# A change to a kernel

A Trainium2 kernel in raw Bass. Each change is traced through the code before it is run; then its result is given, and at the end why.

## The inputs

The reference program's inputs, by name, type and shape:

~~~text
r_dense_features: float32 [2048, 128]
ids: int32 [2048, 26]
tbl_0: float32 [125000, 128]
tbl_1: float32 [1000, 128]
tbl_2: float32 [1250, 128]
tbl_3: float32 [1250, 128]
tbl_4: float32 [12500, 128]
tbl_5: float32 [1250, 128]
tbl_6: float32 [12500, 128]
tbl_7: float32 [1000, 128]
tbl_8: float32 [12500, 128]
tbl_9: float32 [12500, 128]
tbl_10: float32 [1000, 128]
tbl_11: float32 [12500, 128]
tbl_12: float32 [1250, 128]
tbl_13: float32 [12500, 128]
tbl_14: float32 [12500, 128]
tbl_15: float32 [12500, 128]
tbl_16: float32 [1250, 128]
tbl_17: float32 [1000, 128]
tbl_18: float32 [1250, 128]
tbl_19: float32 [1250, 128]
tbl_20: float32 [1000, 128]
tbl_21: float32 [1250, 128]
tbl_22: float32 [1000, 128]
tbl_23: float32 [1250, 128]
tbl_24: float32 [1250, 128]
tbl_25: float32 [1250, 128]
W_top1: float32 [607, 512]
b_top1: float32 [512]
W_top2: float32 [512, 256]
b_top2: float32 [256]
W_top3: float32 [256, 1]
~~~

## The kernel

This version passes the check below.

~~~python
from contextlib import ExitStack
import numpy as np
import concourse.bass as bass
from concourse import mybir
F32 = mybir.dt.float32
I32 = mybir.dt.int32
ALU = mybir.AluOpType
ACT = mybir.ActivationFunctionType
BATCH = 2048
D = 128
NF = 26
NV = NF + 1
SLOT = 32
P = 128
TILES = BATCH // P
PAIRS_OF_TILES = TILES // 2
H1, H2 = 512, 256
M1, M2 = H1 // P, H2 // P
SHIFTS = NV // 2
NPAIR = NV * SHIFTS
KT = 3
ROWS = NV // KT
KP = ROWS * SHIFTS
WIDE = NV + SHIFTS
GROUP = 4
NG = (NV + GROUP - 1) // GROUP
GROUPS = [list(range(g * GROUP, min(g * GROUP + GROUP, NV))) for g in range(NG)]
GATHERS = [sum(v < NF for v in vs) for vs in GROUPS]
TBANKS = 3
GRAM_BANKS = 2
QUADS = 4
PER_QUAD = P // QUADS
PER_BANK = PER_QUAD // GRAM_BANKS
def pair_rows():
    rows = []
    for i in range(NV):
        for t in range(1, SHIFTS + 1):
            a, b = sorted((i, (i + t) % NV))
            if b == NF:
                rows.append(D + a)
            else:
                rows.append(D + NF + a * NF - a * (a + 1) // 2 + b - a - 1)
    return rows
def build(nc, dense, ids, tables, w1_pairs, w1_dense, b1, w2, b2, w3, out):
    with ExitStack() as ctx:
        def sb(name, shape, dt=F32):
            return ctx.enter_context(nc.sbuf_tensor(name, shape, dt))
        def sem(name):
            return ctx.enter_context(nc.semaphore(name))
        ident = sb("ident", [P, P])
        w1p = sb("w1p", [KP, KT, H1])
        w1d = sb("w1d", [D, 2, H1])
        w1x = sb("w1x", [D, H1])
        w2s = sb("w2s", [P, M1, H2])
        w3s = sb("w3s", [P, M2])
        b1s = sb("b1s", [P, M1])
        b2s = sb("b2s", [P, M2])
        idx = [sb(f"idx{q}", [P, NF], I32) for q in range(2)]
        rows = [sb(f"rows{q}", [P, NV, D]) for q in range(2)]
        emb = [sb(f"emb{q}", [D, P, SLOT]) for q in range(2)]
        xT = [sb(f"xT{q}", [D, P]) for q in range(2)]
        gram = sb("gram", [P, SLOT, WIDE])
        packed = sb("packed", [P, NPAIR])
        feat = sb("feat", [KP, KT, P])
        h1 = sb("h1", [P, M1, P])
        h2 = sb("h2", [P, M2, P])
        y_sb = sb("y_sb", [1, P])
        psT = [ctx.enter_context(nc.psum_tensor(f"psT{b}", [P, GROUP, P], F32)) for b in range(TBANKS)]
        psG = ctx.enter_context(nc.psum_tensor("psG", [P, GRAM_BANKS, 512], F32))
        psF = ctx.enter_context(nc.psum_tensor("psF", [P, 4, P], F32))
        psH1 = ctx.enter_context(nc.psum_tensor("psH1", [P, M1, P], F32))
        psH2 = ctx.enter_context(nc.psum_tensor("psH2", [P, 4, P], F32))
        psY = psH2[0:1, M2, :]
        consts_loaded = sem("consts_loaded")
        ident_zeroed = sem("ident_zeroed")
        ident_ready = sem("ident_ready")
        pads_zeroed = sem("pads_zeroed")
        w1x_ready = sem("w1x_ready")
        ids_loaded = [sem(f"ids_loaded{q}") for q in range(2)]
        dense_loaded = [sem(f"dense_loaded{q}") for q in range(2)]
        gathered = [[sem(f"gathered{q}_{g}") for g in range(NG)] for q in range(2)]
        transposed = sem("transposed")
        emb_by_act = sem("emb_by_act")
        emb_by_dve = sem("emb_by_dve")
        gram_done = sem("gram_done")
        gram_turned = sem("gram_turned")
        packed_ready = sem("packed_ready")
        feat_turned = sem("feat_turned")
        feat_ready = sem("feat_ready")
        l1_done = sem("l1_done")
        h1_ready = sem("h1_ready")
        l2_done = sem("l2_done")
        h2_ready = sem("h2_ready")
        l3_done = sem("l3_done")
        y_copied = sem("y_copied")
        y_stored = sem("y_stored")
        N_CONSTS = 6
        def moved(pair, n):
            return (emb_by_dve if n % 2 else emb_by_act), NG * pair + (n // 2 + 1)
        def bank_before(pair, n):
            if n >= TBANKS:
                return pair, n - TBANKS
            return pair - 1, max(m for m in range(2 * NG) if m % TBANKS == n)
        def before(pair, q):
            return (pair, 0) if q else (pair - 1, 1)
        block = ctx.enter_context(nc.Block())
        @block.sync
        def _(sp):
            def load(pair, q, fresh):
                if not fresh:
                    sp.wait_ge(transposed, 2 * NG * pair + (NG * q - NG))
                at = bass.ds((2 * pair + q) * P, P)
                sp.dma_start(idx[q][:, :], ids[at, :]).then_inc(ids_loaded[q], 16)
                sp.dma_start(rows[q][:, NF, :], dense[at, :]).then_inc(dense_loaded[q], 16)
            load(0, 0, True)
            load(0, 1, True)
            with sp.Fori(1, PAIRS_OF_TILES) as pair:
                load(pair, 0, False)
                load(pair, 1, False)
        @block.gpsimd
        def _(pool):
            nc.gpsimd.memset(ident[:, :], 0.0).then_inc(ident_zeroed, 1)
            pool.wait_ge(ident_zeroed, 1)
            nc.gpsimd.affine_select(out=ident[:, :], in_=ident[:, :], compare_op=ALU.not_equal, fill=1.0,
                                    base=0, pattern=[[-1, P]], channel_multiplier=1).then_inc(ident_ready, 1)
            freed = pool.alloc_register("freed")
            def gather(pair, q, fresh):
                pool.wait_ge(ids_loaded[q], 16 * pair + 16)
                for g, vectors in enumerate(GROUPS):
                    if not fresh:
                        pool.wait_ge(transposed, freed)
                        pool.reg_add(freed, freed, 1)
                    for v in vectors:
                        if v < NF:
                            pool.indirect_dma_start(
                                out=rows[q][:, v, :], out_offset=None, in_=tables[v],
                                in_offset=bass.IndirectOffsetOnAxis(ap=idx[q][:, v:v + 1], axis=0),
                            ).then_inc(gathered[q][g], 16)
            gather(0, 0, True)
            gather(0, 1, True)
            pool.reg_mov(freed, 1)
            with pool.Fori(1, PAIRS_OF_TILES) as pair:
                gather(pair, 0, False)
                gather(pair, 1, False)
        def move_group(eng, copy, pair, q, g, fresh):
            n = NG * q + g
            eng.wait_ge(transposed, 2 * NG * pair + (n + 1))
            if not fresh:
                eng.wait_ge(gram_done, 2 * pair + (q - 1))
                if g == NG - 1:
                    eng.wait_ge(l1_done, 2 * pair + (q - 1))
            vectors = GROUPS[g]
            last = copy(emb[q][:, :, vectors[0]:vectors[-1] + 1],
                        psT[n % TBANKS][:, 0:len(vectors), :].rearrange("d v b -> d b v"))
            if g == NG - 1:
                last = copy(xT[q][:, :], psT[n % TBANKS][:, NF - vectors[0], :])
            return last
        @block.scalar
        def _(act):
            act.dma_start(w1p[:, :, :], w1_pairs).then_inc(consts_loaded, 16)
            act.dma_start(w1d[:, :, :], w1_dense).then_inc(consts_loaded, 16)
            act.dma_start(b1s[:, :], b1).then_inc(consts_loaded, 16)
            act.dma_start(w2s[:, :, :], w2).then_inc(consts_loaded, 16)
            act.dma_start(b2s[:, :], b2).then_inc(consts_loaded, 16)
            act.dma_start(w3s[:, :], w3).then_inc(consts_loaded, 16)
            def move(pair, q, fresh):
                for g in range(NG):
                    if (NG * q + g) % 2 == 0:
                        move_group(act, nc.scalar.copy, pair, q, g, fresh).then_inc(emb_by_act, 1)
            def head(pair, q, fresh):
                act.wait_ge(l1_done, 2 * pair + (q + 1))
                act.wait_ge(l2_done, 2 * pair + q)
                for m in range(M1):
                    nc.scalar.activation(h1[:, m, :], psH1[:, m, :], ACT.Relu,
                                         bias=b1s[:, m:m + 1]).then_inc(h1_ready, 1)
                act.wait_ge(l2_done, 2 * pair + (q + 1))
                act.wait_ge(l3_done, 2 * pair + q)
                for m in range(M2):
                    nc.scalar.activation(h2[:, m, :], psH2[:, m, :], ACT.Relu,
                                         bias=b2s[:, m:m + 1]).then_inc(h2_ready, 1)
                act.wait_ge(l3_done, 2 * pair + (q + 1))
                if not fresh:
                    act.wait_ge(y_stored, 32 * pair + 16 * q)
                nc.scalar.copy(y_sb[:, :], psY).then_inc(y_copied, 1)
                act.wait_ge(y_copied, 2 * pair + (q + 1))
                act.dma_start(out[:, bass.ds((2 * pair + q) * P, P)], y_sb[:, :]).then_inc(y_stored, 16)
            move(0, 0, True)
            act.wait_ge(consts_loaded, 16 * N_CONSTS)
            move(0, 1, True)
            head(0, 0, True)
            with act.Fori(1, PAIRS_OF_TILES) as pair:
                move(pair, 0, False)
                head(pair - 1, 1, False)
                move(pair, 1, False)
                head(pair, 0, False)
            head(PAIRS_OF_TILES - 1, 1, False)
            act.wait_ge(y_stored, 16 * TILES)
        @block.vector
        def _(dve):
            for q in range(2):
                nc.vector.memset(emb[q][:, :, NV:SLOT], 0.0).then_inc(pads_zeroed, 1)
            dve.wait_ge(consts_loaded, 16 * N_CONSTS)
            nc.vector.tensor_tensor(w1x[:, :], w1d[:, 0, :], w1d[:, 1, :], ALU.add).then_inc(w1x_ready, 1)
            def move(pair, q, gs, fresh):
                for g in gs:
                    if (NG * q + g) % 2 == 1:
                        move_group(dve, nc.vector.tensor_copy, pair, q, g, fresh).then_inc(emb_by_dve, 1)
            def take_features(pair, q):
                dve.wait_ge(feat_turned, 2 * pair + (q + 1))
                dve.wait_ge(l1_done, 2 * pair + q)
                nc.vector.tensor_copy(feat[:, :, :], psF[0:KP, 0:KT, :]).then_inc(feat_ready, 1)
            def turn_gram(pair, q):
                dve.wait_ge(gram_done, 2 * pair + (q + 1))
                dve.wait_ge(packed_ready, 2 * pair + q)
                for lo, n in ((0, NV), (NV, SHIFTS)):
                    src = psG[:, :, 0:PER_BANK * NV].rearrange("p k (g j) -> p j k g", j=NV)[:, 0:n, :, :]
                    dst = gram[:, :, lo:lo + n].rearrange("p i j -> p j i")
                    nc.vector.transpose(dst, src).then_inc(gram_turned, 1)
                dve.wait_ge(gram_turned, 4 * pair + (2 * q + 2))
                dve.wait_ge(feat_turned, 2 * pair + q)
                src = gram[:, :, :].rearrange("p i j -> p (i j)")[:, 1:NV * (WIDE + 1) + 1]
                src = src.rearrange("p (i j) -> p i j", j=WIDE + 1)[:, :, 0:SHIFTS]
                dst = packed[:, :].rearrange("p (i t) -> p i t", t=SHIFTS)
                nc.vector.tensor_copy(dst, src).then_inc(packed_ready, 1)
            move(0, 0, range(NG), True)
            turn_gram(0, 0)
            def step(pair, q, fresh):
                move(pair, q, range(0, 4), fresh)
                take_features(*before(pair, q))
                move(pair, q, range(4, NG), fresh)
                turn_gram(pair, q)
            step(0, 1, True)
            with dve.Fori(1, PAIRS_OF_TILES) as pair:
                step(pair, 0, False)
                step(pair, 1, False)
            take_features(PAIRS_OF_TILES - 1, 1)
        @block.tensor
        def _(pe):
            def turn_rows(pair, q, gs, fresh):
                for g in gs:
                    n = NG * q + g
                    if GATHERS[g]:
                        pe.wait_ge(gathered[q][g], (16 * GATHERS[g]) * pair + 16 * GATHERS[g])
                    if NF in GROUPS[g]:
                        pe.wait_ge(dense_loaded[q], 16 * pair + 16)
                    if not fresh or n >= TBANKS:
                        pe.wait_ge(*moved(*bank_before(pair, n)))
                    for k, v in enumerate(GROUPS[g]):
                        last = nc.tensor.transpose(psT[n % TBANKS][:, k, :], rows[q][:, v, :], ident[:, :])
                    last.then_inc(transposed, 1)
            def products(pair, q, bank):
                if bank == 0:
                    pe.wait_ge(*moved(pair, NG * q + NG - 1))
                    pe.wait_ge(*moved(pair, NG * q + NG - 2))
                    pe.wait_ge(gram_turned, 4 * pair + 2 * q)
                for g in range(PER_BANK):
                    for c in range(QUADS):
                        b = c * PER_QUAD + bank * PER_BANK + g
                        last = nc.tensor.matmul(
                            psG[c * SLOT:(c + 1) * SLOT, bank, g * NV:(g + 1) * NV],
                            emb[q][:, b, :], emb[q][:, b, 0:NV], start=True, stop=True)
                if bank == GRAM_BANKS - 1:
                    last.then_inc(gram_done, 1)
            def turn_features(pair, q):
                pe.wait_ge(packed_ready, 2 * pair + (q + 1))
                pe.wait_ge(feat_ready, 2 * pair + q)
                for k in range(KT):
                    last = nc.tensor.transpose(psF[0:KP, k, :], packed[:, k * KP:(k + 1) * KP], ident[:, :])
                last.then_inc(feat_turned, 1)
            def layer1(pair, q):
                pe.wait_ge(feat_ready, 2 * pair + (q + 1))
                pe.wait_ge(h1_ready, (2 * M1) * pair + M1 * q)
                for m in range(M1):
                    cols = slice(m * P, (m + 1) * P)
                    nc.tensor.matmul(psH1[:, m, :], w1x[:, cols], xT[q][:, :], start=True, stop=False)
                    for k in range(KT):
                        last = nc.tensor.matmul(psH1[:, m, :], w1p[:, k, cols], feat[:, k, :],
                                                start=False, stop=(k == KT - 1))
                last.then_inc(l1_done, 1)
            def layer2(pair, q):
                pe.wait_ge(h1_ready, (2 * M1) * pair + (M1 * q + M1))
                pe.wait_ge(y_copied, 2 * pair + q)
                for m in range(M2):
                    for k in range(M1):
                        last = nc.tensor.matmul(psH2[:, m, :], w2s[:, k, m * P:(m + 1) * P], h1[:, k, :],
                                                start=(k == 0), stop=(k == M1 - 1))
                last.then_inc(l2_done, 1)
            def layer3(pair, q):
                pe.wait_ge(h2_ready, (2 * M2) * pair + (M2 * q + M2))
                for k in range(M2):
                    last = nc.tensor.matmul(psY, w3s[:, k:k + 1], h2[:, k, :],
                                            start=(k == 0), stop=(k == M2 - 1))
                last.then_inc(l3_done, 1)
            pe.wait_ge(ident_ready, 1)
            turn_rows(0, 0, range(NG), True)
            pe.wait_ge(pads_zeroed, 2)
            products(0, 0, 0)
            products(0, 0, 1)
            pe.wait_ge(consts_loaded, 16 * N_CONSTS)
            pe.wait_ge(w1x_ready, 1)
            def step(pair, q, fresh):
                done = before(pair, q)
                turn_rows(pair, q, range(0, 4), fresh)
                turn_features(*done)
                turn_rows(pair, q, range(4, NG), fresh)
                layer1(*done)
                products(pair, q, 0)
                layer2(*done)
                products(pair, q, 1)
                layer3(*done)
            step(0, 1, True)
            with pe.Fori(1, PAIRS_OF_TILES) as pair:
                step(pair, 0, False)
                step(pair, 1, False)
            final = (PAIRS_OF_TILES - 1, 1)
            turn_features(*final)
            layer1(*final)
            layer2(*final)
            layer3(*final)
def kernel(**inputs):
    from concourse import bacc
    from concourse.bass_utils import run_bass_kernel_spmd
    w1 = np.asarray(inputs["W_top1"])
    w2 = np.asarray(inputs["W_top2"])
    w3 = np.asarray(inputs["W_top3"])
    arrays = {
        "dense": np.asarray(inputs["r_dense_features"]),
        "ids": np.asarray(inputs["ids"]),
        "w1_pairs": w1[pair_rows()].reshape(KT, KP, H1).transpose(1, 0, 2),
        "w1_dense": np.stack([w1[:D], w1[-D:]], axis=1),
        "b1": np.asarray(inputs["b_top1"]).reshape(M1, P).T,
        "w2": w2.reshape(M1, P, H2).transpose(1, 0, 2),
        "b2": np.asarray(inputs["b_top2"]).reshape(M2, P).T,
        "w3": w3.reshape(M2, P).T,
    }
    for f in range(NF):
        arrays[f"tbl_{f}"] = np.asarray(inputs[f"tbl_{f}"])
    arrays = {k: np.ascontiguousarray(v) for k, v in arrays.items()}
    nc = bacc.Bacc("TRN2", target_bir_lowering=False, num_devices=1)
    arg = {k: nc.dram_tensor(k, v.shape, mybir.dt.from_np(v.dtype), kind="ExternalInput").ap()
           for k, v in arrays.items()}
    out = nc.dram_tensor("y", [1, BATCH], F32, kind="ExternalOutput").ap()
    build(nc, arg["dense"], arg["ids"], [arg[f"tbl_{f}"] for f in range(NF)], arg["w1_pairs"],
          arg["w1_dense"], arg["b1"], arg["w2"], arg["b2"], arg["w3"], out)
    r = run_bass_kernel_spmd(nc, [arrays], core_ids=[0])
    return r.results[0]["y"].reshape(BATCH, 1)
~~~

## The check

Each version is built for the chip and then run in the instruction-level simulator with its race detector on. The run must end, and the outputs must be finite and agree with the reference within bounds. A version can fail by a data race, a semaphore race, a deadlock, NaN or inf, wrong values, a read of memory that it has not written, or a refusal by the build. The simulator fills memory that was never written with NaN and refuses most reads of bytes that still belong to an earlier tile. The race detector takes semaphore waits and drains, with what follows from them, as order. Queue order serves between TensorE's matmuls and transposes, except in the row-tile case below; on another engine it does not order a compute instruction's write after an earlier compute instruction's read, whatever the distance. It also counts as data races, when nothing orders them, two engines on one PSUM bank and 32-partition quadrant, reads included; two matmuls from different row tiles of one tiling mode into one bank and quadrant; and two Pool instructions in which different Q7 cores both read or both write the same 16 partitions, the cores being counted from each operand's start partition. A wait on an engine's compute instruction covers its earlier compute instructions. Most reads of SBUF or PSUM bytes last written under another tensor's name are refused, padding included.

## Change 1, to the kernel above

~~~diff
--- before.py
+++ after.py
@@ -3,13 +3,24 @@
 import concourse.bass as bass
 from concourse import mybir
 F32 = mybir.dt.float32
+F32R = mybir.dt.float32r
+F16 = mybir.dt.float16
 I32 = mybir.dt.int32
 ALU = mybir.AluOpType
 ACT = mybir.ActivationFunctionType
 BATCH = 2048
 D = 128
 NF = 26
+VOCAB = [125000, 1000, 1250, 1250, 12500, 1250, 12500, 1000, 12500, 12500, 1000, 12500, 1250,
+         12500, 12500, 12500, 1250, 1000, 1250, 1250, 1000, 1250, 1000, 1250, 1250, 1250]
+PICKED = [f for f in range(NF) if VOCAB[f] == min(VOCAB)]
+NP = len(PICKED)
+CH = 8
+KR = min(VOCAB) // CH
+GATHERED = [f for f in range(NF) if f not in PICKED]
 NV = NF + 1
+VECTORS = [NF] + GATHERED + PICKED
+NR = 1 + len(GATHERED)
 SLOT = 32
 P = 128
 TILES = BATCH // P
@@ -23,10 +34,19 @@
 KP = ROWS * SHIFTS
 WIDE = NV + SHIFTS
 GROUP = 4
-NG = (NV + GROUP - 1) // GROUP
-GROUPS = [list(range(g * GROUP, min(g * GROUP + GROUP, NV))) for g in range(NG)]
-GATHERS = [sum(v < NF for v in vs) for vs in GROUPS]
+NG = (NR + GROUP - 1) // GROUP
+GROUPS = [list(range(g * GROUP, min(g * GROUP + GROUP, NR))) for g in range(NG)]
+GATHERS = [sum(s > 0 for s in slots) for slots in GROUPS]
+LOOKS = NP // 2
 TBANKS = 3
+PASSAGE = ([x for k in range(LOOKS) for x in (("look", 0, k), ("turn", 0, k))]
+           + [("turn", 0, g) for g in range(LOOKS, NG)] + [("turn", 1, g) for g in range(NG)])
+MOVER = [x[0] == "look" or (x[1] == 0 and x[2] % 2 == 1 and x[2] >= LOOKS) or (x[1] == 1 and x[2] % 2 == 0)
+         for x in PASSAGE]
+assert len(PASSAGE) % TBANKS == 0
+EARLY = [[0, 1, 2, 3], [9, 10, 11]]
+LATE = [[4, 5, 6, 7, 8], [12, 13, 14]]
+HALVES = [range(0, NP // 2), range(NP // 2, NP)]
 GRAM_BANKS = 2
 QUADS = 4
 PER_QUAD = P // QUADS
@@ -35,13 +55,13 @@
     rows = []
     for i in range(NV):
         for t in range(1, SHIFTS + 1):
-            a, b = sorted((i, (i + t) % NV))
+            a, b = sorted((VECTORS[i], VECTORS[(i + t) % NV]))
             if b == NF:
                 rows.append(D + a)
             else:
                 rows.append(D + NF + a * NF - a * (a + 1) // 2 + b - a - 1)
     return rows
-def build(nc, dense, ids, tables, w1_pairs, w1_dense, b1, w2, b2, w3, out):
+def build(nc, dense, ids, ids_picked, tables, w1_pairs, w1_dense, b1, w2, b2, w3, out):
     with ExitStack() as ctx:
         def sb(name, shape, dt=F32):
             return ctx.enter_context(nc.sbuf_tensor(name, shape, dt))
@@ -56,9 +76,18 @@
         b1s = sb("b1s", [P, M1])
         b2s = sb("b2s", [P, M2])
         idx = [sb(f"idx{q}", [P, NF], I32) for q in range(2)]
-        rows = [sb(f"rows{q}", [P, NV, D]) for q in range(2)]
+        rows = [sb(f"rows{q}", [P, NR, D]) for q in range(2)]
         emb = [sb(f"emb{q}", [D, P, SLOT]) for q in range(2)]
         xT = [sb(f"xT{q}", [D, P]) for q in range(2)]
+        raw = [sb(f"raw{j}", [KR, CH, D]) for j in range(2)]
+        high = [sb(f"high{f}", [KR, CH, D], F32R) for f in range(NP)]
+        low = [sb(f"low{f}", [KR, CH, D], F32R) for f in range(NP)]
+        row_i = sb("row_i", [KR, CH], I32)
+        row_f = sb("row_f", [KR, CH])
+        ids_int = sb("ids_int", [P, PAIRS_OF_TILES * 2 * NP], I32)
+        ids_col = sb("ids_col", [P, 2, NP], F16)
+        ident_h = sb("ident_h", [P, P], F16)
+        hot = [sb(f"hot{f}", [KR, CH, 2 * P], F32R) for f in range(NP)]
         gram = sb("gram", [P, SLOT, WIDE])
         packed = sb("packed", [P, NPAIR])
         feat = sb("feat", [KP, KT, P])
@@ -67,11 +96,13 @@
         y_sb = sb("y_sb", [1, P])
         psT = [ctx.enter_context(nc.psum_tensor(f"psT{b}", [P, GROUP, P], F32)) for b in range(TBANKS)]
         psG = ctx.enter_context(nc.psum_tensor("psG", [P, GRAM_BANKS, 512], F32))
+        psI = ctx.enter_context(nc.psum_tensor("psI", [P, 2, 2 * P], F32))
+        psH1 = ctx.enter_context(nc.psum_tensor("psH1", [P, M1, P], F32))
         psF = ctx.enter_context(nc.psum_tensor("psF", [P, 4, P], F32))
-        psH1 = ctx.enter_context(nc.psum_tensor("psH1", [P, M1, P], F32))
-        psH2 = ctx.enter_context(nc.psum_tensor("psH2", [P, 4, P], F32))
-        psY = psH2[0:1, M2, :]
+        psH2 = psF
+        psY = psF[0:1, KT, :]
         consts_loaded = sem("consts_loaded")
+        picks_loaded = sem("picks_loaded")
         ident_zeroed = sem("ident_zeroed")
         ident_ready = sem("ident_ready")
         pads_zeroed = sem("pads_zeroed")
@@ -79,6 +110,16 @@
         ids_loaded = [sem(f"ids_loaded{q}") for q in range(2)]
         dense_loaded = [sem(f"dense_loaded{q}") for q in range(2)]
         gathered = [[sem(f"gathered{q}_{g}") for g in range(NG)] for q in range(2)]
+        raw_loaded = [sem(f"raw_loaded{j}") for j in range(2)]
+        high_ready = sem("high_ready")
+        low_ready = sem("low_ready")
+        ident_h_ready = sem("ident_h_ready")
+        rows_numbered = sem("rows_numbered")
+        row_f_ready = sem("row_f_ready")
+        ids_col_ready = sem("ids_col_ready")
+        ids_spread = sem("ids_spread")
+        hot_ready = sem("hot_ready")
+        looked_up = sem("looked_up")
         transposed = sem("transposed")
         emb_by_act = sem("emb_by_act")
         emb_by_dve = sem("emb_by_dve")
@@ -96,11 +137,10 @@
         y_stored = sem("y_stored")
         N_CONSTS = 6
         def moved(pair, n):
-            return (emb_by_dve if n % 2 else emb_by_act), NG * pair + (n // 2 + 1)
-        def bank_before(pair, n):
-            if n >= TBANKS:
-                return pair, n - TBANKS
-            return pair - 1, max(m for m in range(2 * NG) if m % TBANKS == n)
+            ours = [m for m in range(len(PASSAGE)) if MOVER[m] == MOVER[n]]
+            return (emb_by_act if MOVER[n] else emb_by_dve), len(ours) * pair + (ours.index(n) + 1)
+        def bank_free(pair, n):
+            return moved(pair, n - TBANKS) if n >= TBANKS else moved(pair - 1, n - TBANKS + len(PASSAGE))
         def before(pair, q):
             return (pair, 0) if q else (pair - 1, 1)
         block = ctx.enter_context(nc.Block())
@@ -111,9 +151,14 @@
                     sp.wait_ge(transposed, 2 * NG * pair + (NG * q - NG))
                 at = bass.ds((2 * pair + q) * P, P)
                 sp.dma_start(idx[q][:, :], ids[at, :]).then_inc(ids_loaded[q], 16)
-                sp.dma_start(rows[q][:, NF, :], dense[at, :]).then_inc(dense_loaded[q], 16)
+                sp.dma_start(rows[q][:, 0, :], dense[at, :]).then_inc(dense_loaded[q], 16)
             load(0, 0, True)
             load(0, 1, True)
+            sp.dma_start(ids_int[:, :], ids_picked).then_inc(picks_loaded, 16)
+            for k, f in enumerate(PICKED):
+                if k >= 2:
+                    sp.wait_ge(low_ready, k - 1)
+                sp.dma_start(raw[k % 2][:, :, :], tables[f].rearrange("(p c) d -> p c d", c=CH)).then_inc(raw_loaded[k % 2], 16)
             with sp.Fori(1, PAIRS_OF_TILES) as pair:
                 load(pair, 0, False)
                 load(pair, 1, False)
@@ -123,18 +168,20 @@
             pool.wait_ge(ident_zeroed, 1)
             nc.gpsimd.affine_select(out=ident[:, :], in_=ident[:, :], compare_op=ALU.not_equal, fill=1.0,
                                     base=0, pattern=[[-1, P]], channel_multiplier=1).then_inc(ident_ready, 1)
+            nc.gpsimd.iota(row_i[:, :], pattern=[[1, CH]], base=0, channel_multiplier=CH).then_inc(rows_numbered, 1)
             freed = pool.alloc_register("freed")
             def gather(pair, q, fresh):
                 pool.wait_ge(ids_loaded[q], 16 * pair + 16)
-                for g, vectors in enumerate(GROUPS):
+                for g, slots in enumerate(GROUPS):
                     if not fresh:
                         pool.wait_ge(transposed, freed)
                         pool.reg_add(freed, freed, 1)
-                    for v in vectors:
-                        if v < NF:
+                    for s in slots:
+                        if s > 0:
+                            f = VECTORS[s]
                             pool.indirect_dma_start(
-                                out=rows[q][:, v, :], out_offset=None, in_=tables[v],
-                                in_offset=bass.IndirectOffsetOnAxis(ap=idx[q][:, v:v + 1], axis=0),
+                                out=rows[q][:, s, :], out_offset=None, in_=tables[f],
+                                in_offset=bass.IndirectOffsetOnAxis(ap=idx[q][:, f:f + 1], axis=0),
                             ).then_inc(gathered[q][g], 16)
             gather(0, 0, True)
             gather(0, 1, True)
@@ -142,18 +189,31 @@
             with pool.Fori(1, PAIRS_OF_TILES) as pair:
                 gather(pair, 0, False)
                 gather(pair, 1, False)
-        def move_group(eng, copy, pair, q, g, fresh):
-            n = NG * q + g
-            eng.wait_ge(transposed, 2 * NG * pair + (n + 1))
+        def emb_free(eng, pair, q):
+            eng.wait_ge(gram_done, 2 * pair + (q - 1))
+        def move(eng, copy, pair, q, n, fresh):
+            kind, _, g = PASSAGE[n]
+            bank = psT[n % TBANKS]
+            if kind == "look":
+                eng.wait_ge(looked_up, LOOKS * pair + (g + 1))
+                if not fresh:
+                    emb_free(eng, pair, 0)
+                    emb_free(eng, pair, 1)
+                slots = slice(NR + 2 * g, NR + 2 * g + 2)
+                for t in range(2):
+                    last = copy(emb[t][:, :, slots], bank[:, :, :].rearrange(
+                        "d (s t) b -> d t b s", t=2)[:, t, :, :])
+                return last
+            eng.wait_ge(transposed, 2 * NG * pair + (NG * q + g + 1))
             if not fresh:
-                eng.wait_ge(gram_done, 2 * pair + (q - 1))
-                if g == NG - 1:
+                emb_free(eng, pair, q)
+            slots = GROUPS[g]
+            last = copy(emb[q][:, :, slots[0]:slots[-1] + 1],
+                        bank[:, 0:len(slots), :].rearrange("d s b -> d b s"))
+            if g == 0:
+                if not fresh:
                     eng.wait_ge(l1_done, 2 * pair + (q - 1))
-            vectors = GROUPS[g]
-            last = copy(emb[q][:, :, vectors[0]:vectors[-1] + 1],
-                        psT[n % TBANKS][:, 0:len(vectors), :].rearrange("d v b -> d b v"))
-            if g == NG - 1:
-                last = copy(xT[q][:, :], psT[n % TBANKS][:, NF - vectors[0], :])
+                last = copy(xT[q][:, :], bank[:, 0, :])
             return last
         @block.scalar
         def _(act):
@@ -163,10 +223,10 @@
             act.dma_start(w2s[:, :, :], w2).then_inc(consts_loaded, 16)
             act.dma_start(b2s[:, :], b2).then_inc(consts_loaded, 16)
             act.dma_start(w3s[:, :], w3).then_inc(consts_loaded, 16)
-            def move(pair, q, fresh):
-                for g in range(NG):
-                    if (NG * q + g) % 2 == 0:
-                        move_group(act, nc.scalar.copy, pair, q, g, fresh).then_inc(emb_by_act, 1)
+            def fill(pair, q, fresh):
+                for n, x in enumerate(PASSAGE):
+                    if x[1] == q and MOVER[n]:
+                        move(act, nc.scalar.copy, pair, q, n, fresh).then_inc(emb_by_act, 1)
             def head(pair, q, fresh):
                 act.wait_ge(l1_done, 2 * pair + (q + 1))
                 act.wait_ge(l2_done, 2 * pair + q)
@@ -184,27 +244,40 @@
                 nc.scalar.copy(y_sb[:, :], psY).then_inc(y_copied, 1)
                 act.wait_ge(y_copied, 2 * pair + (q + 1))
                 act.dma_start(out[:, bass.ds((2 * pair + q) * P, P)], y_sb[:, :]).then_inc(y_stored, 16)
-            move(0, 0, True)
+            for k in range(NP):
+                act.wait_ge(raw_loaded[k % 2], 16 * (k // 2 + 1))
+                nc.scalar.copy(high[k][:, :, :], raw[k % 2][:, :, :]).then_inc(high_ready, 1)
+            fill(0, 0, True)
             act.wait_ge(consts_loaded, 16 * N_CONSTS)
-            move(0, 1, True)
+            fill(0, 1, True)
             head(0, 0, True)
             with act.Fori(1, PAIRS_OF_TILES) as pair:
-                move(pair, 0, False)
+                fill(pair, 0, False)
                 head(pair - 1, 1, False)
-                move(pair, 1, False)
+                fill(pair, 1, False)
                 head(pair, 0, False)
             head(PAIRS_OF_TILES - 1, 1, False)
             act.wait_ge(y_stored, 16 * TILES)
         @block.vector
         def _(dve):
-            for q in range(2):
-                nc.vector.memset(emb[q][:, :, NV:SLOT], 0.0).then_inc(pads_zeroed, 1)
-            dve.wait_ge(consts_loaded, 16 * N_CONSTS)
-            nc.vector.tensor_tensor(w1x[:, :], w1d[:, 0, :], w1d[:, 1, :], ALU.add).then_inc(w1x_ready, 1)
-            def move(pair, q, gs, fresh):
-                for g in gs:
-                    if (NG * q + g) % 2 == 1:
-                        move_group(dve, nc.vector.tensor_copy, pair, q, g, fresh).then_inc(emb_by_dve, 1)
+            def fill(pair, ns, fresh):
+                for n in ns:
+                    if not MOVER[n]:
+                        move(dve, nc.vector.tensor_copy, pair, PASSAGE[n][1], n, fresh).then_inc(emb_by_dve, 1)
+            def take_ids(pair, fresh):
+                if not fresh:
+                    dve.wait_ge(ids_spread, NP * pair)
+                nc.vector.tensor_copy(ids_col[:, :, :].rearrange("p t k -> p (t k)"),
+                                      ids_int[:, bass.ds(2 * NP * pair, 2 * NP)]).then_inc(ids_col_ready, 1)
+            def mark(pair, ks, fresh):
+                for k in ks:
+                    dve.wait_ge(ids_spread, NP * pair + (k + 1))
+                    if not fresh:
+                        dve.wait_ge(looked_up, LOOKS * pair + (k // 2 + 1 - LOOKS))
+                    nc.vector.tensor_tensor(
+                        hot[k][:, :, :], psI[0:KR, k % 2, :].unsqueeze(1).broadcast_to([KR, CH, 2 * P]),
+                        row_f[:, :].unsqueeze(2).broadcast_to([KR, CH, 2 * P]), ALU.is_equal,
+                    ).then_inc(hot_ready, 1)
             def take_features(pair, q):
                 dve.wait_ge(feat_turned, 2 * pair + (q + 1))
                 dve.wait_ge(l1_done, 2 * pair + q)
@@ -222,36 +295,86 @@
                 src = src.rearrange("p (i j) -> p i j", j=WIDE + 1)[:, :, 0:SHIFTS]
                 dst = packed[:, :].rearrange("p (i t) -> p i t", t=SHIFTS)
                 nc.vector.tensor_copy(dst, src).then_inc(packed_ready, 1)
-            move(0, 0, range(NG), True)
+            for q in range(2):
+                nc.vector.memset(emb[q][:, :, NV:SLOT], 0.0).then_inc(pads_zeroed, 1)
+            dve.wait_ge(ident_ready, 1)
+            nc.vector.tensor_copy(ident_h[:, :], ident[:, :]).then_inc(ident_h_ready, 1)
+            dve.wait_ge(rows_numbered, 1)
+            nc.vector.tensor_copy(row_f[:, :], row_i[:, :]).then_inc(row_f_ready, 1)
+            dve.wait_ge(row_f_ready, 1)
+            dve.wait_ge(picks_loaded, 16)
+            take_ids(0, True)
+            for k in range(NP):
+                mark(0, [k], True)
+                dve.wait_ge(high_ready, k + 1)
+                nc.vector.tensor_tensor(low[k][:, :, :], raw[k % 2][:, :, :], high[k][:, :, :].bitcast(F32),
+                                        ALU.subtract).then_inc(low_ready, 1)
+            dve.wait_ge(consts_loaded, 16 * N_CONSTS)
+            nc.vector.tensor_tensor(w1x[:, :], w1d[:, 0, :], w1d[:, 1, :], ALU.add).then_inc(w1x_ready, 1)
+            def step(pair, q, fresh, more):
+                fill(pair, EARLY[q], fresh)
+                take_features(*before(pair, q))
+                fill(pair, LATE[q], fresh)
+                if more:
+                    if q == 0:
+                        take_ids(pair + 1, False)
+                    mark(pair + 1, HALVES[q], False)
+                turn_gram(pair, q)
+            fill(0, EARLY[0] + LATE[0], True)
+            take_ids(1, False)
+            mark(1, HALVES[0], False)
             turn_gram(0, 0)
-            def step(pair, q, fresh):
-                move(pair, q, range(0, 4), fresh)
-                take_features(*before(pair, q))
-                move(pair, q, range(4, NG), fresh)
-                turn_gram(pair, q)
-            step(0, 1, True)
-            with dve.Fori(1, PAIRS_OF_TILES) as pair:
-                step(pair, 0, False)
-                step(pair, 1, False)
+            step(0, 1, True, True)
+            with dve.Fori(1, PAIRS_OF_TILES - 1) as pair:
+                step(pair, 0, False, True)
+                step(pair, 1, False, True)
+            step(PAIRS_OF_TILES - 1, 0, False, False)
+            step(PAIRS_OF_TILES - 1, 1, False, False)
             take_features(PAIRS_OF_TILES - 1, 1)
         @block.tensor
         def _(pe):
-            def turn_rows(pair, q, gs, fresh):
-                for g in gs:
-                    n = NG * q + g
-                    if GATHERS[g]:
-                        pe.wait_ge(gathered[q][g], (16 * GATHERS[g]) * pair + 16 * GATHERS[g])
-                    if NF in GROUPS[g]:
-                        pe.wait_ge(dense_loaded[q], 16 * pair + 16)
-                    if not fresh or n >= TBANKS:
-                        pe.wait_ge(*moved(*bank_before(pair, n)))
-                    for k, v in enumerate(GROUPS[g]):
-                        last = nc.tensor.transpose(psT[n % TBANKS][:, k, :], rows[q][:, v, :], ident[:, :])
-                    last.then_inc(transposed, 1)
+            def spread(pair, k):
+                pe.wait_ge(ids_col_ready, pair + 1)
+                if not (isinstance(pair, int) and pair == 0 and k < 2):
+                    pe.wait_ge(hot_ready, NP * pair + (k - 1))
+                for t in range(2):
+                    last = nc.tensor.matmul(psI[0:KR, k % 2, t * P:(t + 1) * P],
+                                            ids_col[:, t, k:k + 1].broadcast_to([P, KR]), ident_h[:, :],
+                                            start=True, stop=True)
+                last.then_inc(ids_spread, 1)
+            def bank_taken(pair, n, fresh):
+                if not fresh or n >= TBANKS:
+                    pe.wait_ge(*bank_free(pair, n))
+            def look(pair, n, fresh):
+                g = PASSAGE[n][2]
+                pe.wait_ge(hot_ready, NP * pair + (2 * g + 2))
+                bank_taken(pair, n, fresh)
+                for j in range(2):
+                    k = 2 * g + j
+                    if fresh:
+                        pe.wait_ge(low_ready, k + 1)
+                    parts = [(part, c) for part in (high[k], low[k]) for c in range(CH)]
+                    for m, (part, c) in enumerate(parts):
+                        last = nc.tensor.matmul(psT[n % TBANKS][:, 2 * j:2 * j + 2, :], part[:, c, :], hot[k][:, c, :],
+                                                start=(m == 0), stop=(m == len(parts) - 1))
+                last.then_inc(looked_up, 1)
+            def turn(pair, n, fresh):
+                _, q, g = PASSAGE[n]
+                pe.wait_ge(gathered[q][g], (16 * GATHERS[g]) * pair + 16 * GATHERS[g])
+                if g == 0:
+                    pe.wait_ge(dense_loaded[q], 16 * pair + 16)
+                bank_taken(pair, n, fresh)
+                for j, s in enumerate(GROUPS[g]):
+                    last = nc.tensor.transpose(psT[n % TBANKS][:, j, :], rows[q][:, s, :], ident[:, :])
+                last.then_inc(transposed, 1)
+            def pass_on(pair, ns, fresh):
+                for n in ns:
+                    (look if PASSAGE[n][0] == "look" else turn)(pair, n, fresh)
             def products(pair, q, bank):
                 if bank == 0:
-                    pe.wait_ge(*moved(pair, NG * q + NG - 1))
-                    pe.wait_ge(*moved(pair, NG * q + NG - 2))
+                    final = LATE[q][-1]
+                    pe.wait_ge(*moved(pair, final))
+                    pe.wait_ge(*moved(pair, max(n for n in range(final) if MOVER[n] != MOVER[final])))
                     pe.wait_ge(gram_turned, 4 * pair + 2 * q)
                 for g in range(PER_BANK):
                     for c in range(QUADS):
@@ -263,7 +386,7 @@
                     last.then_inc(gram_done, 1)
             def turn_features(pair, q):
                 pe.wait_ge(packed_ready, 2 * pair + (q + 1))
-                pe.wait_ge(feat_ready, 2 * pair + q)
+                pe.wait_ge(y_copied, 2 * pair + q)
                 for k in range(KT):
                     last = nc.tensor.transpose(psF[0:KP, k, :], packed[:, k * KP:(k + 1) * KP], ident[:, :])
                 last.then_inc(feat_turned, 1)
@@ -279,7 +402,6 @@
                 last.then_inc(l1_done, 1)
             def layer2(pair, q):
                 pe.wait_ge(h1_ready, (2 * M1) * pair + (M1 * q + M1))
-                pe.wait_ge(y_copied, 2 * pair + q)
                 for m in range(M2):
                     for k in range(M1):
                         last = nc.tensor.matmul(psH2[:, m, :], w2s[:, k, m * P:(m + 1) * P], h1[:, k, :],
@@ -291,27 +413,38 @@
                     last = nc.tensor.matmul(psY, w3s[:, k:k + 1], h2[:, k, :],
                                             start=(k == 0), stop=(k == M2 - 1))
                 last.then_inc(l3_done, 1)
-            pe.wait_ge(ident_ready, 1)
-            turn_rows(0, 0, range(NG), True)
+            def step(pair, q, fresh, more):
+                done = before(pair, q)
+                pass_on(pair, EARLY[q], fresh)
+                turn_features(*done)
+                pass_on(pair, LATE[q], fresh)
+                layer1(*done)
+                if more:
+                    spread(pair + 1, HALVES[q][0])
+                    spread(pair + 1, HALVES[q][1])
+                products(pair, q, 0)
+                layer2(*done)
+                if more:
+                    spread(pair + 1, HALVES[q][2])
+                products(pair, q, 1)
+                layer3(*done)
+            pe.wait_ge(ident_h_ready, 1)
+            for k in range(NP):
+                spread(0, k)
+            pass_on(0, EARLY[0] + LATE[0], True)
+            for k in HALVES[0]:
+                spread(1, k)
             pe.wait_ge(pads_zeroed, 2)
             products(0, 0, 0)
             products(0, 0, 1)
             pe.wait_ge(consts_loaded, 16 * N_CONSTS)
             pe.wait_ge(w1x_ready, 1)
-            def step(pair, q, fresh):
-                done = before(pair, q)
-                turn_rows(pair, q, range(0, 4), fresh)
-                turn_features(*done)
-                turn_rows(pair, q, range(4, NG), fresh)
-                layer1(*done)
-                products(pair, q, 0)
-                layer2(*done)
-                products(pair, q, 1)
-                layer3(*done)
-            step(0, 1, True)
-            with pe.Fori(1, PAIRS_OF_TILES) as pair:
-                step(pair, 0, False)
-                step(pair, 1, False)
+            step(0, 1, True, True)
+            with pe.Fori(1, PAIRS_OF_TILES - 1) as pair:
+                step(pair, 0, False, True)
+                step(pair, 1, False, True)
+            step(PAIRS_OF_TILES - 1, 0, False, False)
+            step(PAIRS_OF_TILES - 1, 1, False, False)
             final = (PAIRS_OF_TILES - 1, 1)
             turn_features(*final)
             layer1(*final)
@@ -333,6 +466,7 @@
         "b2": np.asarray(inputs["b_top2"]).reshape(M2, P).T,
         "w3": w3.reshape(M2, P).T,
     }
+    arrays["ids_picked"] = arrays["ids"][:, PICKED].reshape(TILES, P, NP).transpose(1, 0, 2).reshape(P, -1)
     for f in range(NF):
         arrays[f"tbl_{f}"] = np.asarray(inputs[f"tbl_{f}"])
     arrays = {k: np.ascontiguousarray(v) for k, v in arrays.items()}
@@ -340,7 +474,7 @@
     arg = {k: nc.dram_tensor(k, v.shape, mybir.dt.from_np(v.dtype), kind="ExternalInput").ap()
            for k, v in arrays.items()}
     out = nc.dram_tensor("y", [1, BATCH], F32, kind="ExternalOutput").ap()
-    build(nc, arg["dense"], arg["ids"], [arg[f"tbl_{f}"] for f in range(NF)], arg["w1_pairs"],
+    build(nc, arg["dense"], arg["ids"], arg["ids_picked"], [arg[f"tbl_{f}"] for f in range(NF)], arg["w1_pairs"],
           arg["w1_dense"], arg["b1"], arg["w2"], arg["b2"], arg["w3"], out)
     r = run_bass_kernel_spmd(nc, [arrays], core_ids=[0])
     return r.results[0]["y"].reshape(BATCH, 1)
~~~

### Trace

1. Hunks in order.
- Constants: `PICKED` = fields 1, 7, 10, 17, 20, 22; NP 6, KR 125, NR 21, NG 6, GATHERS [3,4,4,4,4,1], LOOKS 3.
- `pair_rows` maps through `VECTORS`.
- New SBUF tensors `raw`, `high`, `low`, `hot`, `row_i`, `row_f`, `ids_int`, `ids_col`, `ident_h`; `rows` shrinks.
- PSUM: new `psI`; `psH2` and `psY` become `psF`.
- Eleven new semaphores; `moved` rewritten, `bank_free` new.
- SP loads `ids_int` and six tables; Pool adds `iota`, gathers by slot.
- `move`, `fill`, `take_ids`, `mark`, `spread`, `look`, `turn` are new.
- The `y_copied` wait moves from `layer2` to `turn_features`, replacing `feat_ready`.
- The last pair is peeled on DVE and PE.

2. PASSAGE has 15 entries: n=0,2,4 looks; n=1,3,5,6,7,8 tile-0 groups 0..5; n=9..14 tile-1 groups 0..5. ACT moves 0,2,4,6,8,9,11,13 (8 per pair); DVE moves 1,3,5,7,10,12,14 (7 per pair). `bank_free(1,0)` = `moved(0,12)` = `emb_by_dve` ≥ 6, the previous user of bank 0. Both `fill`s run in ascending n, matching `ours.index`. `transposed` rises 12 per pair = 2·NG, tile 0 first, so the SP and Pool counts hold.

3. Space. PSUM: 3+2+1+1+1 = 8 banks; `psI` is 2·256·4 = 2048 bytes. SBUF bytes per partition: old constants 512+6144+4096+2048+4096+8+16+8 = 16928; `idx` 208; `rows` 21504; `emb` 32768; `xT` 1024; `raw` 8192; `high`+`low` 49152; `hot` 49152; `row_*` 64; `ids_int` 384; `ids_col` 24; `ident_h` 256; `gram` 5120; `packed` 1404; `feat` 1536; `h1`, `h2`, `y_sb` 3584. Total 191300, about 187 KiB, some 21 KiB under 208 KiB.

4. Does the merged `psF` bank stay ordered? Take tile index T = 2·pair+q.
- `turn_features(T)` waits `y_copied` ≥ T, the ACT copy of psY for T−1, which covers ACT's earlier h2 reads. That copy followed `l3_done`, which followed `layer1(T-1)` and its `feat_ready` ≥ T wait, so DVE's earlier read is covered too.
- `layer2(T)` overwrites `psF[:,0:2]` after `layer1(T)` waited `feat_ready` ≥ T+1.
- `layer3` writes slot 3 after `h2_ready` is complete.
- Can the new wait deadlock? In step(1,0), PE needs `y_copied` ≥ 1 from `head(0,0)`, which ACT runs before `fill(1,0)`. In step(1,1), PE needs `head(0,1)`, which follows `fill(1,0)`; that needs `transposed` and `looked_up` from step(1,0), already issued. No cycle.

5. Operand legality. `psI` is fp32 output from fp16 operands; ids ≤ 999 are exact in fp16. The `look` output is 256 fp32 columns, within a bank, and its two groups run one after the other, so the second `start` clears bits only of a finished group. `mark` takes one PSUM input and one SBUF input. The subtract takes two SBUF inputs at partition 0. `raw` is plain F32, so the SP DMA does not cast. How the builder treats a step-0 stationary operand or float32r with 125 rows, the Trainium skill does not say; the verdict does not rest on it.

6. Values. The table row is p·8+c, and `iota` gives 8p+c. `psI[m, t·128+n]` = id of sample n. `look` columns are (j,t,b), which `"d (s t) b -> d t b s"` splits correctly into slots 21+2g+j = `PICKED[2g+j]`. `ids_picked` columns run (tile,k), so `ds(12·pair, 12)` is (t,k). All slots 0..26 get written, and the memset covers 27..31.

7. `raw` reuse. SP load k waits `low_ready` ≥ k−1, the subtract for k−2, which itself waited `high_ready` ≥ k−1, ACT's read. Only one DMA per `raw_loaded` slot is in flight. Ordered.

8. `psI` in the prologue. The bank holds both halves: `psI[:,0,:]` is bytes 0..1023 and `psI[:,1,:]` is bytes 1024..2047 of one 2 KiB bank, partitions 0..124, all four quadrants.
- PE: `spread(0,0)` waits `ids_col_ready` ≥ 1, writes half 0, increments `ids_spread` to 1.
- PE: `spread(0,1)` has `pair == 0 and k < 2`, so it skips the `hot_ready` wait and writes half 1.
- DVE: `mark(0,[0])` waits `ids_spread` ≥ 1 only, then reads `psI[0:KR, 0, :]`.

Is the read of `mark(0,0)` ordered against the matmuls of `spread(0,1)`? After them: that would need `ids_spread` ≥ 2, and the wait is for 1. Before them: that would need `hot_ready` ≥ 1 on PE, and the only wait in `spread(0,1)` is `ids_col_ready` ≥ 1, incremented before the mark. Neither order exists. The Trainium skill, page "PSUM — Partial Sum Buffer", states that a different address in the same bank and quadrant still collides, and the check counts two engines on one bank and quadrant as a race.

9. Later trips show the same gap. `spread(0,2)` waits `hot_ready` ≥ 1, mark 0 only, while mark 1 may still read half 1. In step(0,1), `spread(1,3)` waits ≥ 8 (mark(1,1)), while mark(1,2) is covered through `gram_turned` ≥ 2, awaited in... `products(0,1,0)`, which comes after the two spreads; but `packed_ready` ≥ 1 in `turn_features(0,0)` already covers it. `spread(1,4)` waits ≥ 9, mark(1,2), while mark(1,3) waits `ids_spread` ≥ 10 and reads the bank unordered against it. On the last trip, pair 6, `spread(7,4)` waits ≥ 45 against mark(7,3), the 46th. The wait value `k - 1` guards by address, one mark short of guarding the bank.

10. Is anything met before step 8? `ident_h` follows `ident_ready`; `row_f` follows `rows_numbered` and DVE waits `row_f_ready`; `take_ids(0)` follows `picks_loaded` ≥ 16. `iota` writes `row_i`, a different tensor from `ident`, with both operands starting at partition 0, so the same cores serve the same partitions. The two memsets write pads only. Nothing earlier fails.

11. Remaining places.
- `hot[k]` rewrite waits `looked_up` ≥ 3·pair+k//2−2: for pair 1, k=0 that is 1, the look that read `hot[0]`.
- `take_ids(1)` waits `ids_spread` ≥ 6, all reads of `ids_col`.
- A look move into `emb[1]` waits `gram_done` ≥ 2·pair, the products of (pair−1,1), issued in the previous PE step.
- `xT[0]` at n=1 waits `l1_done` ≥ 2·pair−1, issued in step(pair−1,1). `xT[1]` at n=9 waits ≥ 2·pair, issued in step(pair,0).
- `products` q=0 waits moved 8 (ACT) and 7 (DVE); q=1 waits 14 and 13, which cover the looks as earlier ACT work.
- ACT and DVE both write `emb[0]`, in disjoint slots.

12. Weighing. Space fits, counts agree, the lookup arithmetic matches, and no wait cycle appears. The one fault found is the missing order between `mark`'s DVE read and the next `spread`'s PE write in the single bank of `psI`. It does not depend on the schedule, since no semaphore chain links the two, and it arises at k=0/1 of pair 0. A build refusal of the broadcast or float32r operands would come earlier but is not shown by any printed line. The expected result is a PSUM bank data race on `psI`.

Verdict before the run: it fails with a data race (chance of passing: 4 in 100).

### Result

The version failed with a data race.

~~~text
PsumBankConflict: PSUM bank conflict (core 0): DVE READ(psI) and the earlier PE WRITE(psI) both use PSUM bank 5, partitions 0-31, and nothing orders them: the earlier instruction is PE instruction #4 and engine DVE is only synchronized with PE instructions through #2.
Prior Instruction I-863 :  PE Matmult out=[dt.float32@psI_set+384:[[512, 125], [1, 128]]] in=[dt.float16@ident_h_set:[[128, 128], [1, 128]], dt.float16@ids_col_set+7:[[12, 128], [0, 125]]] start_tensor_calc=True stop_tensor_calc=True tile_size=(128, 128) tile_position=(0, 0)  update:S[ids_spread]++1
Current Instruction I-596 : DVE TensorTensor wait:S[ids_spread]>=1 out=[dt.float32r@hot0_set:[[2048, 125], [1, 2048]]] in=[dt.float32@psI_set:[[512, 125], [0, 8], [1, 256]], dt.float32@row_f_set:[[8, 125], [1, 8], [0, 256]]] op=AluOpType.is_equal  update:S[hot_ready]++1
~~~

## Trying a fix

Steps 8 and 9 found this fault: PE instruction #4 writes `psI_set+384` in `spread(0, 1)`, while `mark` with `S[ids_spread]>=1` covers PE only through #2, in bank 5. Each later spread must wait for the immediately preceding mark, since no PSUM bank is spare.

~~~diff
--- before.py
+++ after.py
@@ -336,6 +336,6 @@
             def spread(pair, k):
                 pe.wait_ge(ids_col_ready, pair + 1)
-                if not (isinstance(pair, int) and pair == 0 and k < 2):
-                    pe.wait_ge(hot_ready, NP * pair + (k - 1))
+                if not (isinstance(pair, int) and pair == 0 and k == 0):
+                    pe.wait_ge(hot_ready, NP * pair + k)
                 for t in range(2):
                     last = nc.tensor.matmul(psI[0:KR, k % 2, t * P:(t + 1) * P],
~~~

The wait now counts all marks before the spread, and `mark` still waits for its own spread, so PE and DVE alternate on the bank. The new risk is deadlock. Within a step, the marks follow only moves, features and ids whose PE work precedes the spreads; in the prologue, the subtractions between marks need only ACT and SP. No cycle appears. Space and values are unchanged; a hidden fault in the float32r lookup is the main remaining risk. Chance of passing: 89 in 100.

The patched version passed the check.

The passing run confirms that the alternation closes the reported conflict and that no deadlock appears; the patched version was not run on a chip. The patch cures the fault and also covers the later-trip gap, since `NP * pair + k` counts every earlier mark. It gives up the intended overlap of a DVE read of one `psI` half with a PE write of the other; the lookup itself stays. The attempt's "must" is too strong: two spreads into the two halves, then two marks that each wait for both spreads, then the next spread after both marks, would also order the bank.

## Why change 1 failed

The rule is in the Trainium skill, "PSUM — Partial Sum Buffer": two engines on one bank and quadrant collide even at disjoint columns. On a chip, where the two overlap, the run ends with status 1004 and the colliding read can return wrong ids. Before the change there was no `psI`; `psH2` and `psY`, which shared a bank, were guarded by waits on every earlier read by ACT.

The trace in hindsight. Step 8 decided it: it named the pair of accesses and the missing wait in each direction. Step 1 miscounts: the change adds twelve semaphores under eleven names, since `raw_loaded` is two. The result settles step 5's doubt about the build: it accepted the step-0 `ids_col` operand and the float32r tensors, and the patched version keeps both; their behaviour on a chip is not run. The message reports one conflict and none of the later-trip races of step 9; the patched version lacks them. The merged `psF` waits of step 4 are unchanged and passed with the rest.

To carry over. When a change double-buffers inside one PSUM tensor, compute whether the halves share a 2 KiB bank and quadrant; if they do, check that a chain of waits puts each access by one engine, to either half, before or after every access by another engine.
